# A change to a kernel

A Trainium2 kernel in Tile for eight cores. Each change is traced through the code before it is run; then its result is given, and at the end why.

## The inputs

From the reference program:

~~~python
kernel_name = 'mk_perceiver_d1_seqx_r4_9c0083'
~~~

The reference program's inputs, by name, type and shape, before any split over the cores:

~~~text
x: bfloat16 [2, 256, 256]
ctx_1024: bfloat16 [2, 4096, 256]
L0_xattn_w_q: bfloat16 [256, 1024]
L0_xattn_w_k: bfloat16 [256, 1024]
L0_xattn_w_v: bfloat16 [256, 1024]
L0_xattn_w_o: bfloat16 [1024, 256]
L0_attn_Wq: bfloat16 [256, 1024]
L0_attn_Wkv: bfloat16 [256, 2048]
L0_attn_Wo: bfloat16 [1024, 256]
L0_attn_pre_proj: bfloat16 [16, 16]
L0_attn_post_proj: bfloat16 [16, 16]
L0_attn_mem_k: bfloat16 [16, 16, 64]
L0_attn_mem_v: bfloat16 [16, 16, 64]
L0_ffn_w_gate: bfloat16 [768, 256]
L0_ffn_w_up: bfloat16 [768, 256]
L0_ffn_w_down: bfloat16 [256, 768]
~~~

## The kernel

This version passes the check below. Parts that the changes do not touch are left out, as marked.

~~~python
from concourse import bass, mybir
from concourse.libnrt import (
    PhysicalAddress,
    get_dma_mask_from_physical,
    logical_to_physical_core_id,
)
BF = mybir.dt.bfloat16
F32 = mybir.dt.float32
I16 = mybir.dt.int16
U16 = mybir.dt.uint16
ALU = mybir.AluOpType
ACTF = mybir.ActivationFunctionType
AX = mybir.AxisListType
POOL = mybir.EngineType.Pool
ALL8 = [list(range(8))]
QMAX = 32767.0
SAFE = 60.0
def input_shard_spec():
    grp = ("core_b", "hbm")
    all8 = ("core_a", "core_b", "hbm")
    return {
        "x": ("core_a", None, None),
        "ctx_1024": ("core_a", "hbm", None),
        "L0_xattn_w_q": (None, grp),
        "L0_xattn_w_k": (None, grp),
        "L0_xattn_w_v": (None, grp),
        "L0_ffn_w_gate": (all8, None),
        "L0_ffn_w_up": (all8, None),
        "L0_ffn_w_down": (all8, None),
    }
def _peers(arm):
    me = arm.logical % 8
    base = arm.logical - me
    out = []
    for r in range(8):
        phys = logical_to_physical_core_id(base + r, arm.node_id_4, trn_type="TRN2")
        out.append((r, phys, PhysicalAddress.from_phys(phys)))
    return me, int(arm) % 128, out
def _engine_sets(src, peers, wanted):
    legal = {r: get_dma_mask_from_physical(src, phys) for r, phys, _ in peers if r in wanted}
    far = [r for r in wanted if legal[r] != 0xFFFF]
# ... lines 42 to 55 left out
    return masks
def _transfer(mask, src, dst, pa, sem):
    return bass.RemoteDMATransfer(
        dma_engine_mask=mask,
        srcs=[src],
        dsts=[bass.Dst(dst, rid=pa.rid, pnc=pa.pnc, write_sem=sem)],
    )
def kernel(tc, ins, outs):
# ... lines 64 to 67 left out
    V, S, T, G, SP = nc.vector, nc.scalar, nc.tensor, nc.gpsimd, nc.sync
    r_v = V.partition_id() % 4
    r_sp = SP.partition_id() % 4
    with tc.sbuf_pool(name="main", bufs=1) as mp:
        ctxn = mp.tile([128, 16, 256], BF, name="ctxn")
        cv = ctx[0].rearrange("(p c) d -> p c d", c=16)
        xt = mp.tile([128, 2, 256], BF, name="xt")
        wq = mp.tile([128, 2, 256], BF, name="wq")
        wk = mp.tile([128, 2, 256], BF, name="wk")
        wv = mp.tile([128, 2, 256], BF, name="wv")
        SP.dma_start(out=xt[:], in_=x[0].rearrange("(c p) d -> p c d", p=128))
        S.dma_start(out=ctxn[:, 0:4, :], in_=cv[:, 0:4, :])
        SP.dma_start(out=wk[:], in_=ins["L0_xattn_w_k"][:, :].rearrange("(c p) n -> p c n", p=128))
        S.dma_start(out=ctxn[:, 4:8, :], in_=cv[:, 4:8, :])
# ... lines 82 to 85 left out
        wgu = mp.tile([96, 2, 256], BF, name="wgu")
        SP.dma_start(out=wgu[:, 0, :], in_=ins["L0_ffn_w_gate"][:, :])
        SP.dma_start(out=wgu[:, 1, :], in_=ins["L0_ffn_w_up"][:, :])
        wdn = mp.tile([32, 768], BF, name="wdn")
        SP.dma_start(out=wdn[:], in_=ins["L0_ffn_w_down"][:, :])
        idb = mp.tile([128, 128], BF, name="idb")
        G.memset(idb[:], 0.0)
        G.affine_select(out=idb[:], in_=idb[:], compare_op=ALU.not_equal, fill=1.0, base=0,
                        pattern=[[-1, 128]], channel_multiplier=1)
        mhalf = mp.tile([128, 2], F32, name="mhalf")
        G.memset(mhalf[:], -0.5)
        warm = mp.tile([128, 2], F32, name="warm")
        S.activation(warm[:], mhalf[:], ACTF.Exp)
        VA = mp.tile([128, 32, 4, 65], BF, name="VA")
        ctxT = mp.tile([128, 4, 2, 512], BF, name="ctxT")
        ctxR = [mp.tile([128, 2, 2, 512], BF, name=f"ctxR{h}") for h in range(2)]
        def layernorm(src, dst, tag):
            p, n = src[0].shape[0], len(src)
            st = mp.tile([p, n, 6], F32, name=f"st{tag}")
            mv = mp.tile([p, n, 2], F32, name=f"mv{tag}")
            ve = mp.tile([p, n], F32, name=f"ve{tag}")
            rs = mp.tile([p, n], F32, name=f"rs{tag}")
            for k in range(n):
                V.bn_stats(out=st[:, k, :], in_=src[k])
                V.bn_aggr(out=mv[:, k, :], in_=st[:, k, :])
            V.tensor_scalar(ve[:], mv[:, :, 1], 1e-5, None, ALU.add)
            G.tensor_tensor(rs[:], ve[:], mhalf[0:p, 0:n], ALU.pow)
            def apply(k):
                V.tensor_scalar(dst[k], src[k], mv[:, k, 0:1], rs[:, k : k + 1], ALU.subtract, ALU.mult)
            return apply
        KT = mp.tile([128, 2, 4096], BF, name="KT")
        qT = mp.tile([128, 2, 256], BF, name="qT")
        xn = mp.tile([128, 2, 256], BF, name="xn")
        xnT = mp.tile([128, 2, 256], BF, name="xnT")
        on = mp.tile([128, 2, 4, 64], BF, name="on")
        oT = [mp.tile([128, 2, 128], BF, name=f"oT{t}") for t in range(2)]
        wTg = mp.tile([128, 4, 96], BF, name="wTg")
        wTd = mp.tile([128, 6, 32], BF, name="wTd")
        oT_all = [mp.tile([128, 4, 2, 128], BF, name=f"oT_all{t}") for t in range(2)]
        wt_all_gu = mp.tile([128, 4, 8, 96], BF, name="wt_all_gu")
        wt_all_d = mp.tile([128, 8, 6, 32], BF, name="wt_all_d")
        mx_all = mp.tile([5, 8], F32, name="mx_all")
        yall = mp.tile([64, 8, 256], BF, name="yall")
        sg = mp.tile([96, 2, 8], F32, name="sg")
        rg = mp.tile([96, 2, 8], F32, name="rg")
        tg = mp.tile([96, 2, 8, 32], F32, name="tg")
        qg = mp.tile([96, 2, 8, 32], I16, name="qg")
        dg = mp.tile([96, 2, 8, 32], BF, name="dg")
        sd = mp.tile([32, 24], F32, name="sd")
        rd = mp.tile([32, 24], F32, name="rd")
        td = mp.tile([32, 24, 32], F32, name="td")
        qd = mp.tile([32, 24, 32], I16, name="qd")
        dd = mp.tile([32, 24, 32], BF, name="dd")
# ... lines 139 to 155 left out
        wo = mp.tile([128, 8, 256], BF, name="wo")
        aWq = mp.tile([128, 2, 1024], BF, name="aWq")
        aWkv = mp.tile([128, 2, 2048], BF, name="aWkv")
        aWo = mp.tile([128, 8, 256], BF, name="aWo")
        preE = mp.tile([128, 16], BF, name="preE")
        postE = mp.tile([128, 16], BF, name="postE")
        memk = mp.tile([16, 16, 64], BF, name="memk")
        memv = mp.tile([128, 16, 64], BF, name="memv")
        xown = mp.tile([64, 256], BF, name="xown")
        idf = mp.tile([128, 128], F32, name="idf")
        KT2 = mp.tile([128, 8, 272], BF, name="KT2")
        V2 = mp.tile([96, 3, 1024], BF, name="V2")
        xT2 = mp.tile([128, 2, 272], BF, name="xT2")
        Qbd = mp.tile([128, 8, 8, 4, 8], BF, name="Qbd")
        Pm = mp.tile([128, 8, 288], BF, name="Pm")
        m8 = mp.tile([128, 8], F32, name="m8")
        BDpre = mp.tile([128, 16, 8], BF, name="BDpre")
        BDpost = mp.tile([128, 16, 8], BF, name="BDpost")
        m8s = mp.tile([128, 8], F32, name="m8s")
        i4 = mp.tile([128, 8], F32, name="i4")
        c4 = mp.tile([128, 8], F32, name="c4")
        q4 = mp.tile([128, 1], F32, name="q4")
        tpos = mp.tile([128, 35], F32, name="tpos")
        cm = mp.tile([128, 35], BF, name="cm")
        cmask = mp.tile([128, 32], BF, name="cmask")
        gate = []
        late = mybir.DependencyInfo(mybir.DependencyClass.Sync, mybir.DependencyReason.DATA)
        def late_pool():
            G.memset(memv[:], 0.0)
            G.tensor_copy(idf[:], idb[:])
            G.memset(yall[:], 0.0)
            G.memset(xT2[:, :, 0:16], 0.0)
            G.memset(Qbd[:], 0.0)
            G.memset(Pm[:], 0.0)
            G.iota(i4[:], pattern=[[4, 8]], base=0, channel_multiplier=0, allow_small_or_imprecise_dtypes=True)
            G.iota(tpos[:], pattern=[[1, 35]], base=-3, channel_multiplier=0, allow_small_or_imprecise_dtypes=True)
        def late_dma(**kw):
            tc.add_manual_dep(SP.dma_start(**kw).ins, gate[3].ins.name, late, reason="behind the ctx exchange")
        def late_loads():
            late_dma(out=wo[:], in_=ins["L0_xattn_w_o"][:, :].rearrange("(c p) n -> p c n", p=128))
            late_dma(out=aWq[:], in_=ins["L0_attn_Wq"][:, :].rearrange("(c p) n -> p c n", p=128))
            late_dma(out=aWkv[:], in_=ins["L0_attn_Wkv"][:, :].rearrange("(c p) n -> p c n", p=128))
            late_dma(out=aWo[:], in_=ins["L0_attn_Wo"][:, :].rearrange("(c p) n -> p c n", p=128))
            pre, post = ins["L0_attn_pre_proj"], ins["L0_attn_post_proj"]
            for src, dst in ((pre, preE), (post, postE)):
                late_dma(out=dst[:], in_=src[:, :].unsqueeze(1).broadcast_to([16, 8, 16]))
            late_dma(out=memk[:], in_=ins["L0_attn_mem_k"][:, :, :].rearrange("h m d -> m h d"))
            late_dma(out=memv[0:16, :, :], in_=ins["L0_attn_mem_v"][:, :, :].rearrange("h m d -> m h d"))
            late_dma(
                out=xown[:],
                in_=x[0].rearrange("(i r) d -> r i d", r=4)[bass.ds(r_sp, 1), :, :].rearrange("o i d -> (o i) d"),
            )
        def late_constants(bank):
            V.tensor_reduce(m8[:], idf[:].rearrange("p (h i) -> p i h", i=8), AX.X, ALU.add)
            V.tensor_scalar(m8s[:], m8[:], 0.125, None, ALU.mult)
            m8sb = m8s[:].unsqueeze(1).broadcast_to([128, 16, 8])
            m8b = m8[:].unsqueeze(1).broadcast_to([128, 16, 8])
            G.tensor_tensor(BDpre[:], preE[:].unsqueeze(2).broadcast_to([128, 16, 8]), m8sb, ALU.mult)
            G.tensor_tensor(BDpost[:], postE[:].unsqueeze(2).broadcast_to([128, 16, 8]), m8b, ALU.mult)
            V.tensor_tensor(c4[:], i4[:], m8[:], ALU.mult)
            V.tensor_reduce(q4[:], c4[:], AX.X, ALU.add)
            V.tensor_scalar(cm[:], tpos[:], q4[:], -1e30, ALU.is_gt, ALU.mult)
            V.tensor_copy(cmask[:], cm[:, bass.ds(3 - r_v, 32)])
            mk = bank.tile([128, 8, 16], BF, name="pj", tag="pj")
            for c in range(8):
                T.transpose(mk[:, c, :], memk[:, 2 * c : 2 * c + 2, :], idb[0:16, 0:16])
            V.tensor_copy(KT2[:, :, 0:16], mk[:])
        with (
            tc.psum_pool(name="ps_sc", bufs=2) as psc,
            tc.psum_pool(name="ps_acc", bufs=1) as pacc,
            tc.psum_pool(name="ps_pj", bufs=2) as ppj,
            tc.sbuf_pool(name="ptp", bufs=4) as ptp,
        ):
            kmx = mp.tile([128, 2, 8], BF, name="kmx")
            kbd = mp.tile([128, 2, 2], BF, name="kbd")
            qabs = mp.tile([128, 2, 256], BF, name="qabs")
            okc = mp.tile([128, 1], F32, name="okc")
            okj = mp.tile([128, 8], F32, name="okj")
            one1 = mp.tile([128, 1], F32, name="one1")
            flag = mp.tile([1, 1], mybir.dt.int32, name="flag")
            def bound_keys():
                G.memset(kbd[:], 0.0)
                for hf in range(2):
                    sl = slice(64 * hf, 64 * hf + 64)
                    V.tensor_reduce(kbd[sl, :, hf], kmx[sl, :, :], AX.X, ALU.max, apply_absolute_value=True)
                S.activation(qabs[:], qT[:], ACTF.Abs)
            def bound_check():
                bd = ppj.tile([128, 8], F32, name="pj", tag="pj")
                for q in range(2):
                    for pr in range(2):
                        o = 4 * q + 2 * pr
                        T.matmul(bd[:, o : o + 2], lhsT=qabs[:, pr, 128 * q : 128 * q + 128], rhs=kbd[:, pr, :],
                                 start=True, stop=True, skip_group_check=True)
                V.tensor_scalar(okj[:], bd[:], 8.0 * SAFE, None, ALU.is_le, ALU.add, accum_out=okc[:])
            def bound_flag():
                tot = ppj.tile([1, 1], F32, name="pj", tag="pj")
                T.matmul(tot[:], lhsT=okc[:], rhs=one1[:], start=True, stop=True)
                V.tensor_scalar(flag[:], tot[:], 1023.5, None, ALU.is_lt)
            def exact_softmax():
                ks = mp.tile([128, 4096], BF, name="ks")
                vs = mp.tile([128, 32, 65], BF, name="vs")
                qs = mp.tile([128, 128], BF, name="qs")
                ax = mp.tile([128, 8, 65], F32, name="ax")
                mj = mp.tile([128, 4], F32, name="mj")
                nm = mp.tile([128, 1], F32, name="nm")
                hm = mp.tile([128, 2], F32, name="hm")
                G.memset(hm[:], 0.0)
                for hf in range(2):
                    G.memset(hm[64 * hf : 64 * hf + 64, hf : hf + 1], 1.0)
                def score_block(j):
                    sc = psc.tile([128, 1024], F32, name="sc", tag="sc")
                    for b in range(2):
                        T.matmul(sc[:, 512 * b : 512 * b + 512], lhsT=qs[:],
                                 rhs=ks[:, 1024 * j + 512 * b : 1024 * j + 512 * b + 512],
                                 start=True, stop=True, skip_group_check=True)
                    return sc
                with tc.For_i(0, 8) as i:
                    pr, pq = i // 4, i // 2
                    hf = i % 2
                    V.tensor_scalar(qs[:], qT[:].rearrange("p a (q n) -> p (a q) n", q=2)[:, bass.ds(pq, 1), :]
                                    .rearrange("p o n -> p (o n)"), hm[:, bass.ds(hf, 1)], None, ALU.mult)
                    V.tensor_copy(ks[:], KT[:, bass.ds(pr, 1), :].rearrange("p o n -> p (o n)"))
                    V.tensor_copy(vs[:], VA[:, :, bass.ds(pr * 2 + hf, 1), :].rearrange("p c o e -> p c (o e)"))
                    pa = ppj.tile([128, 65], F32, name="pj", tag="pj")
                    for j in range(4):
                        V.tensor_reduce(mj[:, j : j + 1], score_block(j)[:], AX.X, ALU.max)
                    V.tensor_reduce(nm[:], mj[:], AX.X, ALU.max)
                    V.tensor_scalar(nm[:], nm[:], -0.125, None, ALU.mult)
                    for j in range(4):
                        sc = score_block(j)
                        pe = ptp.tile([128, 1024], BF, name="pt", tag="pt")
                        S.activation(pe[:], sc[:], ACTF.Exp, bias=nm[:], scale=0.125)
                        tp = ppj.tile([128, 1024], BF, name="pj", tag="pj")
                        for c in range(8):
                            T.transpose(tp[:, 128 * c : 128 * c + 128], pe[:, 128 * c : 128 * c + 128], idb[:])
                        pt = ptp.tile([128, 1024], BF, name="pt", tag="pt")
                        V.tensor_copy(pt[:], tp[:])
                        for c in range(8):
                            T.matmul(pa[:], lhsT=pt[:, 128 * c : 128 * c + 128], rhs=vs[:, 8 * j + c, :],
                                     start=(j == 0 and c == 0), stop=(j == 3 and c == 7))
                    V.tensor_copy(ax[:, bass.ds(i, 1), :].rearrange("p o n -> p (o n)"), pa[:])
                for q in range(2):
                    for pr in range(2):
                        V.tensor_copy(acc[q][:, 2 * pr : 2 * pr + 2, :], ax[:, 4 * pr + 2 * q : 4 * pr + 2 * q + 2, :])
            def unit_src(u):
                h, o = u // 2, u % 2
                t = ctxT[:, h, :, :] if h < 4 else ctxR[(h - 4) // 2][:, h % 2, :, :]
                return lambda k, a, n: t[:, k, 256 * o + a : 256 * o + a + n]
            def k_proj(u, evac):
                src = unit_src(u)
                kp = ppj.tile([128, 2, 256], F32, name="pj", tag="pj")
                for pr in range(2):
                    for k in range(2):
                        T.matmul(kp[:, pr, :], lhsT=wk[:, k, 128 * pr : 128 * pr + 128], rhs=src(k, 0, 256),
                                 start=k == 0, stop=k == 1)
                gate.append(evac(KT[:, :, 256 * u : 256 * u + 256], kp[:]))
            def key_max(u):
                if u % 2:
                    V.tensor_reduce(kmx[:, :, u // 2], KT[:, :, 256 * u - 256 : 256 * u + 256], AX.X, ALU.max,
                                    apply_absolute_value=True)
            def v_proj(u, evac):
                src = unit_src(u)
                vp = ppj.tile([128, 2, 4, 64], F32, name="pj", tag="pj")
                for c in range(2):
                    for k in range(2):
                        T.matmul(vp[:, c, :, :], lhsT=src(k, 128 * c, 128), rhs=wv[:, k, :], start=k == 0, stop=k == 1)
                evac(VA[:, 2 * u : 2 * u + 2, :, 0:64], vp[:])
            acc = [pacc.tile([128, 4, 65], F32, name=f"acc{q}") for q in range(2)]
            pts = {}
            def scores(ch):
                sc = psc.tile([128, 2, 2, 256], F32, name="sc", tag="sc")
                for pr in range(2):
                    for hf in range(2):
                        T.matmul(sc[:, hf, pr, :],
                                 lhsT=KT[64 * hf : 64 * hf + 64, pr, 128 * ch : 128 * ch + 128],
                                 rhs=qT[64 * hf : 64 * hf + 64, pr, :], start=True, stop=True,
                                 skip_group_check=True)
                pt = ptp.tile([128, 2, 2, 256], BF, name="pt", tag="pt")
                S.activation(pt[:], sc[:], ACTF.Exp, scale=0.125)
                pts[ch] = pt
            def pv(ch, qs=(0, 1)):
                pt = pts[ch]
                for q in qs:
                    for pr in range(2):
                        for hf in range(2):
                            h = 2 * pr + hf
                            T.matmul(acc[q][:, h, :], lhsT=pt[:, hf, pr, 128 * q : 128 * q + 128], rhs=VA[:, ch, h, :],
                                     start=(ch == 0 and h == 0), stop=(ch == 31), skip_group_check=True)
            def ctx_transpose(h, tp):
                for c in range(4):
                    for k in range(2):
                        T.transpose(tp[:, k, 128 * c : 128 * c + 128],
                                    ctxn[:, 4 * h + c, 128 * k : 128 * k + 128], idb[:])
            sched = {mybir.EngineType.PE, mybir.EngineType.DVE, mybir.EngineType.Activation}
            with tc.manual_schedule(engines=sched):
                xn_apply = layernorm([xt[:, k, :] for k in range(2)], [xn[:, k, :] for k in range(2)], "x")
                tq = [psc.tile([128, 2, 2, 512], BF, name="sc", tag="sc") for _ in range(2)]
# ... lines 353 to 358 left out
                k_proj(0, V.tensor_copy)
                tp = ppj.tile([128, 2, 256], BF, name="pj", tag="pj")
# ... lines 361 to 366 left out
                qp = ppj.tile([128, 2, 256], F32, name="pj", tag="pj")
# ... lines 368 to 384 left out
            G.memset(VA[:, :, :, 64:65], 1.0)
            G.memset(one1[:], 1.0)
            late_pool()
            with tc.manual_schedule(engines=sched):
                for u in range(1, 2):
                    k_proj(u, V.tensor_copy)
                key_max(1)
                for u in range(16):
                    scores(2 * u)
                    scores(2 * u + 1)
                    if u + 2 < 16:
                        k_proj(u + 2, V.tensor_copy)
                    if u == 0:
                        v_proj(0, V.tensor_copy)
                    if u == 1:
                        late_loads()
                    if u > 0:
                        pv(2 * u - 1)
                    if u + 1 < 16:
                        v_proj(u + 1, S.copy if u % 2 else V.tensor_copy)
                    if u > 0 and deq:
                        deq.pop(0)()
                    if u + 2 < 16:
                        key_max(u + 2)
                    if u == 10:
                        tp = ppj.tile([128, 576], BF, name="pj", tag="pj")
# ... lines 411 to 419 left out
                    if u == 12:
                        late_constants(ppj)
                    if u == 13:
                        bound_keys()
                    if u == 14:
                        bound_check()
                    if u < 15:
                        pv(2 * u)
                bound_flag()
                for q in range(2):
                    pv(30, (q,))
                    pv(31, (q,))
# ... lines 432 to 434 left out
            with tc.manual_schedule(engines=sched):
                rden = mp.tile([128, 2, 4], F32, name="rden")
                for q in range(2):
                    V.reciprocal(rden[:, q, :], acc[q][:, :, 64])
                    V.tensor_tensor(on[:, q, :, :], acc[q][:, :, 0:64],
                                    rden[:, q, :].unsqueeze(2).broadcast_to([128, 4, 64]), ALU.mult)
                for q in range(2):
                    tp = ppj.tile([128, 2, 128], BF, name="pj", tag="pj")
                    for pr in range(2):
                        T.transpose(tp[:, pr, :], on[:, q, 2 * pr : 2 * pr + 2, :], idb[:])
                    (V.tensor_copy if q else S.copy)(oT[q][:], tp[:])
        with tc.collective(replica_groups=ALL8, shared_outs=[wt_all_gu[:], wt_all_d[:]], sems=1, stream="w") as cc:
            (rw,) = cc.sems
            inc = 0
# ... lines 449 to 468 left out
        with tc.psum_pool(name="ps_x2", bufs=1) as px2, tc.psum_pool(name="ps2", bufs=7) as p2:
            def bank(shape, dt=F32):
                return p2.tile(shape, dt, name="bk", tag="bk")
            oTo = mp.tile([128, 8, 64], BF, name="oTo")
            xTo = mp.tile([128, 2, 64], BF, name="xTo")
            x1n = mp.tile([128, 2, 256], BF, name="x1n")
            negm = mp.tile([128, 8], F32, name="negm")
            ssum = mp.tile([128, 8], F32, name="ssum")
            rsum = mp.tile([128, 8], F32, name="rsum")
            BDg = mp.tile([128, 8, 128], BF, name="BDg")
            AT = mp.tile([96, 3, 8, 128], BF, name="AT")
            oT2 = [mp.tile([128, 4, 64], BF, name=f"oT2{i}") for i in range(2)]
            x2p = px2.tile([64, 256], F32, name="x2p")
            def k_half(t, i, evac):
                kp = bank([128, 4, 128])
                for c4 in range(4):
                    for k in range(2):
                        c = 4 * i + c4
                        T.matmul(kp[:, c4, :], lhsT=aWkv[:, k, 128 * c : 128 * c + 128],
                                 rhs=xT2[:, k, 16 + 128 * t : 144 + 128 * t], start=k == 0, stop=k == 1)
                evac(KT2[:, 4 * i : 4 * i + 4, 16 + 128 * t : 144 + 128 * t], kp[:])
            def v_block(jc, n):
                m = (96, 96, 80)[jc]
                vp = bank([96, 512])
                if jc == 0:
                    T.matmul(vp[0:m, :], lhsT=idb[:, 0:96], rhs=memv[:, 8 * n : 8 * n + 8, :], start=True, stop=False)
                for k in range(2):
                    T.matmul(vp[0:m, :], lhsT=xT2[:, k, 96 * jc : 96 * jc + m],
                             rhs=aWkv[:, k, 1024 + 512 * n : 1024 + 512 * n + 512],
                             start=(k == 0 and jc > 0), stop=k == 1)
                return lambda evac: evac(V2[0:m, jc, 512 * n : 512 * n + 512], vp[0:m, :])
            def dots(groups):
# ... lines 501 to 511 left out
                ds_ = mp.tile([128, o], BF, name=f"ds{groups[0]}")
                return spans, dp, ds_
            xps = {}
            def mix(spans, ds_):
                xp = bank(ds_.shape)
                T.matmul(xp[:], lhsT=BDpre[:], rhs=ds_[:], start=True, stop=False, skip_group_check=True)
                for g, o, n in spans:
                    T.matmul(xp[:, o + n - 32 : o + n], lhsT=idb[:], rhs=cmask[:], start=False,
                             stop=True, skip_group_check=True)
                    xps[g] = xp[:, o : o + n]
            def rowmax(g):
                V.tensor_reduce(negm[:, g : g + 1], xps[g], AX.X, ALU.max, negate=True)
            def expo(g):
                S.activation(Pm[:, g, 0 : 48 + 32 * g], xps[g], ACTF.Exp, bias=negm[:, g : g + 1],
                             accum_out=ssum[:, g : g + 1])
            def rden2(g, eng):
                V.reciprocal(rsum[:, g : g + 2], ssum[:, g : g + 2])
                for k in (g + 1, g):
                    eng.tensor_scalar(BDg[:, k, :], BDpost[:].rearrange("p k i -> p (k i)"), rsum[:, k : k + 1], None,
                                      ALU.mult)
            def attn_t(j0, j1, g0, g1, evac):
                ap = bank([96, j1 - j0, g1 - g0, 128])
                for jc in range(j0, j1):
                    for g in range(g0, g1):
                        T.matmul(ap[:, jc - j0, g - g0, :], lhsT=Pm[:, g, 96 * jc : 96 * jc + 96],
                                 rhs=BDg[:, g, :], start=True, stop=True, skip_group_check=True)
                evac(AT[:, j0:j1, g0:g1, :], ap[:])
            with tc.manual_schedule(engines=sched):
# ... lines 540 to 635 left out
                for c in range(8):
                    T.matmul(x2p[:], lhsT=oT2[c // 4][:, c % 4, :], rhs=aWo[:, c, :], start=False, stop=c == 7)
            hf32 = mp.tile([64, 1, 256], F32, name="hf32")
            layernorm([x2p[:]], [hf32[:, 0, :]], "x2")(0)
            wdv = wt_all_d[:].rearrange("p r c e -> p c r e")
            hTp = bank([128, 128])
            for k in range(2):
                T.transpose(hTp[:, 64 * k : 64 * k + 64], hf32[:, 0, 128 * k : 128 * k + 128], idf[0:64, 0:64])
            def gate_up(hT):
                gu = []
                for t in range(2):
                    pp = bank([128, 384])
                    for c in range(6):
                        for k in range(2):
                            w = wt_all_gu[:, 2 * t + k, :, :].rearrange("p r e -> p (r e)")
                            T.matmul(pp[:, 64 * c : 64 * c + 64], lhsT=w[:, 128 * c : 128 * c + 128],
                                     rhs=hT[:, 64 * k : 64 * k + 64], start=k == 0, stop=k == 1)
                    gu.append(pp)
                return gu
            st5 = mp.tile([128, 5], F32, name="st5")
            hT0 = mp.tile([128, 128], BF, name="hT0")
            V.tensor_copy(hT0[:], hTp[:])
            V.tensor_reduce(st5[:, 0:1], hTp[:], AX.X, ALU.max, apply_absolute_value=True)
            g0p, u0p = gate_up(hT0)
            th0 = mp.tile([128, 384], F32, name="th0")
            ag = mp.tile([128, 384], F32, name="ag")
            au = mp.tile([128, 384], F32, name="au")
            sl0 = mp.tile([128, 384], F32, name="sl0")
            pr0 = mp.tile([128, 384], F32, name="pr0")
            S.activation(th0[:], g0p[:], ACTF.Tanh, scale=0.5)
            S.activation(ag[:], g0p[:], ACTF.Abs)
            S.activation(au[:], u0p[:], ACTF.Abs)
# ... lines 668 to 673 left out
            mp5 = bank([5, 128])
            T.transpose(mp5[:], st5[:], idf[:])
            m5 = mp.tile([5, 1], F32, name="m5")
            V.tensor_reduce(m5[:], mp5[:], AX.X, ALU.max)
            with tc.collective(replica_groups=ALL8, shared_outs=[mx_all[:]], sems=1, stream="m") as cc:
                (rm,) = cc.sems
# ... lines 680 to 686 left out
            gm = mp.tile([5, 1], F32, name="gm")
            V.tensor_reduce(gm[:], mx_all[:], AX.X, ALU.max)
            bp = bank([128, 5])
            T.matmul(bp[:], lhsT=gm[:].broadcast_to([5, 128]), rhs=idf[0:5, 0:5], start=True, stop=True)
            sv = mp.tile([128, 5], F32, name="sv")
            iv = mp.tile([128, 5], F32, name="iv")
            V.tensor_scalar(sv[:, 0:3], bp[:, 0:3], 1.0 / QMAX, 1e-12, ALU.mult, ALU.max)
            V.tensor_scalar(sv[:, 3:5], bp[:, 3:5], 0.5 / QMAX, 1e-12, ALU.mult, ALU.max)
            V.reciprocal(iv[:], sv[:])
            s_h, s_u, s_g, s_2, s_o = (sv[:, k : k + 1] for k in range(5))
            i_h, i_u, i_g, i_2, i_o = (iv[:, k : k + 1] for k in range(5))
            hi = mp.tile([128, 128], I16, name="hi")
            V.tensor_scalar(hi[:], hTp[:], i_h, None, ALU.mult)
            hT1 = mp.tile([128, 128], BF, name="hT1")
            V.tensor_scalar(hT1[:], hi[:], s_h, None, ALU.mult)
            k4 = mp.tile([128, 3], F32, name="k4")
# ... lines 703 to 706 left out
            gi = mp.tile([128, 384], I16, name="gi")
            th1 = mp.tile([128, 384], F32, name="th1")
            su = mp.tile([128, 384], U16, name="su")
            ui = mp.tile([128, 384], I16, name="ui")
            g2 = mp.tile([128, 384], I16, name="g2")
            oi = mp.tile([128, 384], I16, name="oi")
            ob = mp.tile([128, 384], BF, name="ob")
# ... lines 714 to 726 left out
            x2s = mp.tile([64, 256], F32, name="x2s")
            S.copy(x2s[:], x2p[:])
            ysb = mp.tile([64, 256], BF, name="ysb")
# ... lines 730 to 742 left out
~~~

## The check

Each version is built for the chip and then run in the instruction-level simulator with its race detector on. The run must end, and the outputs must be finite and agree with the reference within bounds. A version can fail by a data race, a semaphore race, a deadlock, NaN or inf, wrong values, a read of memory that it has not written, or a refusal by the build. The simulator fills memory that was never written with NaN and refuses most reads of bytes that still belong to an earlier tile. Tile gives a tile its slot at its first write; tiles of one tag take their slots in the order in which the code first writes them, while other ready work may be reordered; a deadlock over slots is found when the kernel is built.

## Change 1, to the kernel above

~~~diff
--- before.py
+++ after.py
@@ -14,6 +14,7 @@
 POOL = mybir.EngineType.Pool
 ALL8 = [list(range(8))]
 QMAX = 32767.0
+DIRECT = (4, 5, 12, 13, 14, 15)
 SAFE = 60.0
 def input_shard_spec():
     grp = ("core_b", "hbm")
@@ -94,9 +95,13 @@
                         pattern=[[-1, 128]], channel_multiplier=1)
         mhalf = mp.tile([128, 2], F32, name="mhalf")
         G.memset(mhalf[:], -0.5)
+        pid4 = mp.tile([128, 4], F32, name="pid4")
+        pid1 = mp.tile([128, 1], F32, name="pid1")
+        G.memset(pid4[:], 0.0)
+        V.tensor_copy(pid1[:], pid4[:, bass.ds(r_v, 1)])
         warm = mp.tile([128, 2], F32, name="warm")
         S.activation(warm[:], mhalf[:], ACTF.Exp)
-        VA = mp.tile([128, 32, 4, 65], BF, name="VA")
+        VA = mp.tile([128, 32, 4, 64], BF, name="VA")
         ctxT = mp.tile([128, 4, 2, 512], BF, name="ctxT")
         ctxR = [mp.tile([128, 2, 2, 512], BF, name=f"ctxR{h}") for h in range(2)]
         def layernorm(src, dst, tag):
@@ -117,7 +122,6 @@
         qT = mp.tile([128, 2, 256], BF, name="qT")
         xn = mp.tile([128, 2, 256], BF, name="xn")
         xnT = mp.tile([128, 2, 256], BF, name="xnT")
-        on = mp.tile([128, 2, 4, 64], BF, name="on")
         oT = [mp.tile([128, 2, 128], BF, name=f"oT{t}") for t in range(2)]
         wTg = mp.tile([128, 4, 96], BF, name="wTg")
         wTd = mp.tile([128, 6, 32], BF, name="wTd")
@@ -224,27 +228,29 @@
             tc.psum_pool(name="ps_sc", bufs=2) as psc,
             tc.psum_pool(name="ps_acc", bufs=1) as pacc,
             tc.psum_pool(name="ps_pj", bufs=2) as ppj,
-            tc.sbuf_pool(name="ptp", bufs=4) as ptp,
+            tc.sbuf_pool(name="ptp", bufs=6) as ptp,
+            tc.sbuf_pool(name="psum", bufs=3) as psum_,
         ):
-            kmx = mp.tile([128, 2, 8], BF, name="kmx")
-            kbd = mp.tile([128, 2, 2], BF, name="kbd")
+            kmx = mp.tile([128, 24], F32, name="kmx")
+            kjunk = mp.tile([128, 2, 512], BF, name="kjunk")
+            kbd = mp.tile([128, 2], BF, name="kbd")
             qabs = mp.tile([128, 2, 256], BF, name="qabs")
             okc = mp.tile([128, 1], F32, name="okc")
             okj = mp.tile([128, 8], F32, name="okj")
             one1 = mp.tile([128, 1], F32, name="one1")
+            ones64 = mp.tile([128, 64], BF, name="ones64")
             flag = mp.tile([1, 1], mybir.dt.int32, name="flag")
             def bound_keys():
                 G.memset(kbd[:], 0.0)
                 for hf in range(2):
                     sl = slice(64 * hf, 64 * hf + 64)
-                    V.tensor_reduce(kbd[sl, :, hf], kmx[sl, :, :], AX.X, ALU.max, apply_absolute_value=True)
-                S.activation(qabs[:], qT[:], ACTF.Abs)
+                    V.tensor_reduce(kbd[sl, hf : hf + 1], kmx[sl, :], AX.X, ALU.max, apply_absolute_value=True)
             def bound_check():
                 bd = ppj.tile([128, 8], F32, name="pj", tag="pj")
                 for q in range(2):
                     for pr in range(2):
                         o = 4 * q + 2 * pr
-                        T.matmul(bd[:, o : o + 2], lhsT=qabs[:, pr, 128 * q : 128 * q + 128], rhs=kbd[:, pr, :],
+                        T.matmul(bd[:, o : o + 2], lhsT=qabs[:, pr, 128 * q : 128 * q + 128], rhs=kbd[:],
                                  start=True, stop=True, skip_group_check=True)
                 V.tensor_scalar(okj[:], bd[:], 8.0 * SAFE, None, ALU.is_le, ALU.add, accum_out=okc[:])
             def bound_flag():
@@ -259,6 +265,10 @@
                 mj = mp.tile([128, 4], F32, name="mj")
                 nm = mp.tile([128, 1], F32, name="nm")
                 hm = mp.tile([128, 2], F32, name="hm")
+                rx = mp.tile([128, 8], F32, name="rx")
+                xx = mp.tile([128, 8, 64], F32, name="xx")
+                V.memset(vs[:, :, 64:65], 1.0)
+                V.memset(den[:], 1.0)
                 G.memset(hm[:], 0.0)
                 for hf in range(2):
                     G.memset(hm[64 * hf : 64 * hf + 64, hf : hf + 1], 1.0)
@@ -275,7 +285,7 @@
                     V.tensor_scalar(qs[:], qT[:].rearrange("p a (q n) -> p (a q) n", q=2)[:, bass.ds(pq, 1), :]
                                     .rearrange("p o n -> p (o n)"), hm[:, bass.ds(hf, 1)], None, ALU.mult)
                     V.tensor_copy(ks[:], KT[:, bass.ds(pr, 1), :].rearrange("p o n -> p (o n)"))
-                    V.tensor_copy(vs[:], VA[:, :, bass.ds(pr * 2 + hf, 1), :].rearrange("p c o e -> p c (o e)"))
+                    V.tensor_copy(vs[:, :, 0:64], VA[:, :, bass.ds(pr * 2 + hf, 1), :].rearrange("p c o e -> p c (o e)"))
                     pa = ppj.tile([128, 65], F32, name="pj", tag="pj")
                     for j in range(4):
                         V.tensor_reduce(mj[:, j : j + 1], score_block(j)[:], AX.X, ALU.max)
@@ -294,33 +304,38 @@
                             T.matmul(pa[:], lhsT=pt[:, 128 * c : 128 * c + 128], rhs=vs[:, 8 * j + c, :],
                                      start=(j == 0 and c == 0), stop=(j == 3 and c == 7))
                     V.tensor_copy(ax[:, bass.ds(i, 1), :].rearrange("p o n -> p (o n)"), pa[:])
+                V.reciprocal(rx[:], ax[:, :, 64])
+                V.tensor_tensor(xx[:], ax[:, :, 0:64], rx[:].unsqueeze(2).broadcast_to([128, 8, 64]), ALU.mult)
                 for q in range(2):
                     for pr in range(2):
-                        V.tensor_copy(acc[q][:, 2 * pr : 2 * pr + 2, :], ax[:, 4 * pr + 2 * q : 4 * pr + 2 * q + 2, :])
+                        T.transpose(accT[:, pr, 128 * q : 128 * q + 128], xx[:, 4 * pr + 2 * q : 4 * pr + 2 * q + 2, :],
+                                    idf[:])
             def unit_src(u):
                 h, o = u // 2, u % 2
                 t = ctxT[:, h, :, :] if h < 4 else ctxR[(h - 4) // 2][:, h % 2, :, :]
                 return lambda k, a, n: t[:, k, 256 * o + a : 256 * o + a + n]
-            def k_proj(u, evac):
+            def k_proj(u):
                 src = unit_src(u)
                 kp = ppj.tile([128, 2, 256], F32, name="pj", tag="pj")
                 for pr in range(2):
                     for k in range(2):
                         T.matmul(kp[:, pr, :], lhsT=wk[:, k, 128 * pr : 128 * pr + 128], rhs=src(k, 0, 256),
                                  start=k == 0, stop=k == 1)
-                gate.append(evac(KT[:, :, 256 * u : 256 * u + 256], kp[:]))
-            def key_max(u):
+                gate.append(V.tensor_scalar(KT[:, :, 256 * u : 256 * u + 256], kp[:], 1.0, None, ALU.mult, ALU.max,
+                                            accum_out=kmx[:, u : u + 1]))
+            def key_min(u):
                 if u % 2:
-                    V.tensor_reduce(kmx[:, :, u // 2], KT[:, :, 256 * u - 256 : 256 * u + 256], AX.X, ALU.max,
-                                    apply_absolute_value=True)
+                    V.tensor_scalar(kjunk[:], KT[:, :, 256 * u - 256 : 256 * u + 256], 1.0, None, ALU.mult, ALU.min,
+                                    accum_out=kmx[:, 16 + u // 2 : 17 + u // 2])
             def v_proj(u, evac):
                 src = unit_src(u)
                 vp = ppj.tile([128, 2, 4, 64], F32, name="pj", tag="pj")
                 for c in range(2):
                     for k in range(2):
                         T.matmul(vp[:, c, :, :], lhsT=src(k, 128 * c, 128), rhs=wv[:, k, :], start=k == 0, stop=k == 1)
-                evac(VA[:, 2 * u : 2 * u + 2, :, 0:64], vp[:])
-            acc = [pacc.tile([128, 4, 65], F32, name=f"acc{q}") for q in range(2)]
+                evac(VA[:, 2 * u : 2 * u + 2, :, :], vp[:])
+            accT = pacc.tile([128, 2, 256], F32, name="accT")
+            den = pacc.tile([128, 2, 256], F32, name="den")
             pts = {}
             def scores(ch):
                 sc = psc.tile([128, 2, 2, 256], F32, name="sc", tag="sc")
@@ -333,14 +348,24 @@
                 pt = ptp.tile([128, 2, 2, 256], BF, name="pt", tag="pt")
                 S.activation(pt[:], sc[:], ACTF.Exp, scale=0.125)
                 pts[ch] = pt
-            def pv(ch, qs=(0, 1)):
+            def pv(ch):
                 pt = pts[ch]
-                for q in qs:
-                    for pr in range(2):
-                        for hf in range(2):
-                            h = 2 * pr + hf
-                            T.matmul(acc[q][:, h, :], lhsT=pt[:, hf, pr, 128 * q : 128 * q + 128], rhs=VA[:, ch, h, :],
-                                     start=(ch == 0 and h == 0), stop=(ch == 31), skip_group_check=True)
+                for pr in range(2):
+                    for hf in range(2):
+                        T.matmul(accT[64 * hf : 64 * hf + 64, pr, :], lhsT=VA[:, ch, 2 * pr + hf, :],
+                                 rhs=pt[:, hf, pr, :], start=(ch == 0 and pr == 0), stop=(ch == 31),
+                                 skip_group_check=True)
+            sums, dens = {}, []
+            def presum(u, eng):
+                sums[u] = psum_.tile([128, 2, 2, 256], BF, name="sm", tag="sm")
+                eng.tensor_tensor(sums[u][:], pts[2 * u][:], pts[2 * u + 1][:], ALU.add)
+            def row_sums(u, last=False):
+                for src in [sums[u]] if u in sums else [pts[2 * u], pts[2 * u + 1]]:
+                    end = last and src is not pts[2 * u]
+                    for hf in range(2):
+                        T.matmul(den[64 * hf : 64 * hf + 64, :, :], lhsT=ones64[:], rhs=src[:, hf, :, :],
+                                 start=not dens, stop=end, skip_group_check=True)
+                    dens.append(u)
             def ctx_transpose(h, tp):
                 for c in range(4):
                     for k in range(2):
@@ -356,7 +381,7 @@
                 S.copy(ctxT[:, 1, :, :], tq[0][:, 1, :, :])
                 xn_apply(0)
                 xn_apply(1)
-                k_proj(0, V.tensor_copy)
+                k_proj(0)
                 tp = ppj.tile([128, 2, 256], BF, name="pj", tag="pj")
                 for t in range(2):
                     for k in range(2):
@@ -382,30 +407,37 @@
                             _transfer(mask, ctxT[:, 2 * h : 2 * h + 2, :, :], ctxR[h][:], pa, cc.sems[h].sem)])
                 for h in range(2):
                     cc.wait_inc(cc.sems[h], 16, acquire=[ctxR[h][:]])
-            G.memset(VA[:, :, :, 64:65], 1.0)
+            G.memset(ones64[:], 1.0)
             G.memset(one1[:], 1.0)
             late_pool()
             with tc.manual_schedule(engines=sched):
-                for u in range(1, 2):
-                    k_proj(u, V.tensor_copy)
-                key_max(1)
+                k_proj(1)
+                key_min(1)
                 for u in range(16):
                     scores(2 * u)
+                    if u >= 13:
+                        pv(2 * u - 2)
                     scores(2 * u + 1)
                     if u + 2 < 16:
-                        k_proj(u + 2, V.tensor_copy)
-                    if u == 0:
-                        v_proj(0, V.tensor_copy)
+                        k_proj(u + 2)
                     if u == 1:
                         late_loads()
+                        S.activation(qabs[:], qT[:], ACTF.Abs)
+                    v_proj(u, S.copy if u % 2 and u < 8 else V.tensor_copy)
+                    if u + 2 < 16:
+                        key_min(u + 2)
+                    if u not in DIRECT:
+                        presum(u, G)
                     if u > 0:
+                        if u < 13:
+                            pv(2 * u - 2)
                         pv(2 * u - 1)
-                    if u + 1 < 16:
-                        v_proj(u + 1, S.copy if u % 2 else V.tensor_copy)
+                        if u - 1 in DIRECT:
+                            row_sums(u - 1)
+                    if u > 1 and u - 2 not in DIRECT:
+                        row_sums(u - 2)
                     if u > 0 and deq:
                         deq.pop(0)()
-                    if u + 2 < 16:
-                        key_max(u + 2)
                     if u == 10:
                         tp = ppj.tile([128, 576], BF, name="pj", tag="pj")
                         for t in range(2):
@@ -419,30 +451,21 @@
                         V.tensor_copy(wTd[:], tp[:, 384:576].rearrange("p (t e) -> p t e", e=32))
                     if u == 12:
                         late_constants(ppj)
-                    if u == 13:
+                    if u == 14:
                         bound_keys()
-                    if u == 14:
+                    if u == 15:
                         bound_check()
-                    if u < 15:
-                        pv(2 * u)
                 bound_flag()
-                for q in range(2):
-                    pv(30, (q,))
-                    pv(31, (q,))
+                pv(30)
+                pv(31)
+                row_sums(15, last=True)
             unsafe = nc.values_load(flag[0:1, 0:1], min_val=0, max_val=1)
             with tc.If(unsafe > 0):
                 exact_softmax()
             with tc.manual_schedule(engines=sched):
-                rden = mp.tile([128, 2, 4], F32, name="rden")
-                for q in range(2):
-                    V.reciprocal(rden[:, q, :], acc[q][:, :, 64])
-                    V.tensor_tensor(on[:, q, :, :], acc[q][:, :, 0:64],
-                                    rden[:, q, :].unsqueeze(2).broadcast_to([128, 4, 64]), ALU.mult)
-                for q in range(2):
-                    tp = ppj.tile([128, 2, 128], BF, name="pj", tag="pj")
-                    for pr in range(2):
-                        T.transpose(tp[:, pr, :], on[:, q, 2 * pr : 2 * pr + 2, :], idb[:])
-                    (V.tensor_copy if q else S.copy)(oT[q][:], tp[:])
+                for t in range(2):
+                    ts = slice(128 * t, 128 * t + 128)
+                    V.tensor_tensor(oT[t][:], accT[:, :, ts], den[:, :, ts], ALU.divide)
         with tc.collective(replica_groups=ALL8, shared_outs=[wt_all_gu[:], wt_all_d[:]], sems=1, stream="w") as cc:
             (rw,) = cc.sems
             inc = 0
~~~

### Trace

1. Hunks in order:
 - `DIRECT` constant.
 - `pid4`/`pid1`: SBUF tiles, one Pool memset, one Vector copy at `r_v`.
 - `VA` goes from 65 to 64 columns; `on` is dropped.
 - `ptp` goes from 4 to 6 slots; new SBUF pool `psum_` has 3 slots, tag `sm`.
 - `kmx` becomes [128, 24] F32; `kjunk`, `ones64` are new; `kbd` becomes [128, 2].
 - `bound_keys`/`bound_check` follow the new shapes.
 - `exact_softmax` normalises and transposes into `accT`, and sets `den` to 1.
 - `k_proj` evacuates with `accum_out`; `key_min` replaces `key_max`.
 - `acc[q]` becomes `accT` and `den` in `pacc`.
 - `pv` is turned over; `presum` and `row_sums` are new.
 - The loop is reordered; the tail becomes one divide per `t`.

2. `pid4`: `G.memset(pid4[:], 0.0)` comes before the Vector copy of column `r_v`, 0 to 3 of 4. In bounds and written; `pid1` is never read.

3. PSUM banks: `sc` is 2*2*256*4 = 4096 bytes, two banks, two slots: 4. `accT` and `den` are 2048 bytes each: 2. `pj` has two slots of one bank: 2. The total is 8 of 8, as before.

4. `pv` flags. At ch 0, pr 0, `start` is true for hf 0 (partitions 0-63) and hf 1 (64-127), so each clears its own two quadrants of the `accT` bank. pr 1 finds clear bits and overwrites columns 256-511. From ch 1 everything adds. The Trainium skill's PSUM page says a start clears the bank only over the quadrants written, so hf 1 does not disturb hf 0. Operands: `VA[:, ch, h, :]` [128, 64] gives 64 output partitions, `pt[:, hf, pr, :]` 256 columns. Sound.

5. Does every `pv` run once, after its V block? `v_proj(u)` is in trip u. Trip 1 runs pv(0), pv(1); trip 7 runs 12, 13; trip 12 runs 22, 23. Trip 13 runs pv(24) between the scores and pv(25) later; trip 15 runs 28, 29; the tail 30, 31. Each reads VA chunks of the previous trip's `v_proj`. Complete.

6. `row_sums`: trip 2 takes 0 (start, `dens` empty for both hf), 3 takes 1, 4 takes 2, 5 takes 4 (direct) and 3, 6 takes 5. Trips 8 to 12 take 6 to 10, 13 takes 12 and 11, 14 takes 13, 15 takes 14, and the tail takes 15 with stop on its second source. All sixteen are counted once. `ones64` replicates each sum over 64 partitions, matching `accT`.

7. Slots. The pt of chunk 2u reuses that of 2u-6, pair u-3. Its last pair reader is in trip u-2, on PE, or the Pool `presum(u-3)`; both precede. `sm`: `presum(3)` needs slot 0, read by `row_sums(0)` in trip 2. No cycle appears. `pj` tiles are evacuated in trip order, with `S.copy` only for odd u below 8, after that trip's two Exps.

8. `kmx` columns: k_proj 0 to 15 fill columns 0-15; `key_min` at odd u 1 to 15 fills 16-23. The last are in trip 13 and `bound_keys` is in trip 14. Max and min together bound the absolute value; merging pr loosens the bound only towards the exact path. `qabs` is written in trip 1. `gate[3]` is k_proj(3), appended in trip 1 before `late_loads()`. The `accum_out` form is the one `okj` already uses.

9. Exact path: `vs[:, :, 64:65]` is set to 1 and columns 0-63 copied. `xx[:, 4*pr+2*q : ...]` transposes to partition 64*hf+e, the `accT` layout, F32 with `idf`. `den` is 1.0 there. Layout agrees.

10. Tail: `V.tensor_tensor(oT[t][:], accT[:, :, ts], den[:, :, ts], ALU.divide)`. Where do the operands live? `accT = pacc.tile(...)` and `den = pacc.tile(...)`, and `pacc` is `tc.psum_pool`. Both tensor inputs are in PSUM. The removed code multiplied PSUM `acc[q]` by SBUF `rden`, one PSUM input. The Trainium skill's PSUM page states that a VectorE instruction may take at most one tensor input from PSUM, and that a second one is read as zeros with no error. `den` is not a [P, 1] pointer scalar, so the exception does not cover it. The operand pair is against the hardware rule; executed as the chip does it, the divisor would be 0 and `oT` inf. No line copies `den` to SBUF first.

11. SBUF space. Growth: `ptp` +4096, `psum_` +6144, `kjunk` +2048, `xx` and `rx` about +2080, `kmx`, `ones64`, `pid` tiles about +256, less `on` 1024, `VA` 256 and `rden` 32: about 13312 bytes.
 Running sum of printed `mp` tiles, padded to 32 bytes:
 - through `idb` 15104; with `VA`, `ctxT`, `ctxR` and small tiles about 48288;
 - `KT` to `oT` 68768; to `wt_all_d` 83232; to `dd` 97920;
 - late weights through `aWo` 118400; to `Pm` 143872; to `cmask` 144864;
 - bound tiles 148320; exact-softmax tiles 165184;
 - second phase through the `ds` tiles (2560 if they cover all eight groups) about 179360; feed-forward tiles 196704.
 Adding 12288 + 6144 gives about 215136 bytes. The skill's SBUF page gives about 208 KiB usable, 212992. On the same sum the earlier version stood near 201824. So the new total passes the limit by about 2 KB if every `mp` tile holds its own bytes beside the two pools. Left-out lines could only add tiles; whether late `mp` tiles may reuse the pools' bytes is not shown, so this is a likely fault, not a certain one.

12. Pool `presum`: both inputs and output are SBUF BF tiles, legal for that engine. `V.memset(den[:], 1.0)` is a 4-byte PSUM write, legal.

13. Weighing: accumulation, slots and order close. The divide with two PSUM inputs is in the straight path on every schedule, and space is probably exceeded too; both are rules a build would enforce first. If the operand rule is not enforced at build, the page still has the divisor read as zeros; a lenient build and simulator would let it pass. The forecast is a refusal by the build.

Verdict before the run: the build refuses it (chance of passing: 27 in 100).

### Result

The version was refused by the build.

~~~text
AssertionError: tensor_tensor: in0 and in1 cannot both be in PSUM; an instruction reads at most one non-scalar input from PSUM (copy one to SBUF first)
~~~

## Trying a fix

Step 10 found this fault: the message's in0 and in1 are `accT[:, :, ts]` and `den[:, :, ts]`, both from `pacc`. The divisor must reach SBUF first; a reciprocal into a free `sm` slot does that and adds no bytes to step 11's total.

~~~diff
--- before.py
+++ after.py
@@ -464,7 +464,9 @@
                 exact_softmax()
             with tc.manual_schedule(engines=sched):
+                rden = psum_.tile([128, 2, 256], F32, name="sm", tag="sm")
+                V.reciprocal(rden[:], den[:])
                 for t in range(2):
                     ts = slice(128 * t, 128 * t + 128)
-                    V.tensor_tensor(oT[t][:], accT[:, :, ts], den[:, :, ts], ALU.divide)
+                    V.tensor_tensor(oT[t][:], accT[:, :, ts], rden[:, :, ts], ALU.mult)
         with tc.collective(replica_groups=ALL8, shared_outs=[wt_all_gu[:], wt_all_d[:]], sems=1, stream="w") as cc:
             (rw,) = cc.sems
~~~

Each multiply now has one PSUM input, `accT`, and one SBUF input. `rden` needs 2*256*4 = 2048 bytes, exactly an `sm` slot, and the earlier sums are consumed by `row_sums` on PE before the tail, so no slot cycle appears. After the exact path `den` is 1.0 and its reciprocal is 1.0. The main risk is the space total of step 11, about 215136 bytes against about 208 KiB, which the first refusal may have hidden. That estimate is uncertain, so passing remains more likely. Chance of passing: 73 in 100.

The patched version was refused by the build.

~~~text
ValueError: Not enough space for pool "psum" with 6 kb per partition, max_allocated=0 in MemoryType.SB. There was 3.5 kb per partition left
Pool allocated at kernel.py:232
~~~

### A second try, on top of the first

The operand refusal is gone; the first patch held, and the space fault of step 11 that it hid now shows. The message says pool "psum", the change's `psum_` with three 2048-byte `sm` slots, needs 6 kb per partition and 3.5 kb is left, so about 2560 bytes are missing. The change also added two `ptp` slots (4096), `kjunk` (2*512*2 = 2048) and `xx` (8*64*4 = 2048). A repair has to free more than 2560 bytes, best without dropping a slot: with two `sm` slots `presum(u)` would wait for `row_sums(u - 2)`, written after it. `kjunk` is never read and `ks` is used only in `exact_softmax`, after the last `key_min`, so one 8192-byte tile serves both. `xx` fits a `pt` slot exactly, and is written after the exact loop. Together these free 4096 bytes.

~~~diff
--- before.py
+++ after.py
@@ -233,5 +233,5 @@
         ):
             kmx = mp.tile([128, 24], F32, name="kmx")
-            kjunk = mp.tile([128, 2, 512], BF, name="kjunk")
+            kjunk = mp.tile([128, 4096], BF, name="kjunk")
             kbd = mp.tile([128, 2], BF, name="kbd")
             qabs = mp.tile([128, 2, 256], BF, name="qabs")
@@ -259,5 +259,5 @@
                 V.tensor_scalar(flag[:], tot[:], 1023.5, None, ALU.is_lt)
             def exact_softmax():
-                ks = mp.tile([128, 4096], BF, name="ks")
+                ks = kjunk
                 vs = mp.tile([128, 32, 65], BF, name="vs")
                 qs = mp.tile([128, 128], BF, name="qs")
@@ -267,5 +267,4 @@
                 hm = mp.tile([128, 2], F32, name="hm")
                 rx = mp.tile([128, 8], F32, name="rx")
-                xx = mp.tile([128, 8, 64], F32, name="xx")
                 V.memset(vs[:, :, 64:65], 1.0)
                 V.memset(den[:], 1.0)
@@ -305,4 +304,5 @@
                                      start=(j == 0 and c == 0), stop=(j == 3 and c == 7))
                     V.tensor_copy(ax[:, bass.ds(i, 1), :].rearrange("p o n -> p (o n)"), pa[:])
+                xx = ptp.tile([128, 8, 64], F32, name="pt", tag="pt")
                 V.reciprocal(rx[:], ax[:, :, 64])
                 V.tensor_tensor(xx[:], ax[:, :, 0:64], rx[:].unsqueeze(2).broadcast_to([128, 8, 64]), ALU.mult)
@@ -326,5 +326,6 @@
             def key_min(u):
                 if u % 2:
-                    V.tensor_scalar(kjunk[:], KT[:, :, 256 * u - 256 : 256 * u + 256], 1.0, None, ALU.mult, ALU.min,
+                    V.tensor_scalar(kjunk[:, 0:1024].rearrange("p (a n) -> p a n", a=2),
+                                    KT[:, :, 256 * u - 256 : 256 * u + 256], 1.0, None, ALU.mult, ALU.min,
                                     accum_out=kmx[:, 16 + u // 2 : 17 + u // 2])
             def v_proj(u, evac):
~~~

Freeing 4096 bytes against about 2560 missing leaves near 1.5 kb for rounding and for `psum_`. The shared tile is one tile to Tile, written on Vector in both roles, with PE reading it only inside `exact_softmax`; Tile adds the waits for these accesses, so order is kept. `xx` takes a `pt` slot inside the If, as the loop's own tiles do. What remains is a later fault that the build has not reached, such as a pool elsewhere or a slot deadlock; steps 4 to 7 speak against the latter. Chance of passing: 74 in 100.

The patched version passed the check.

The run confirms that both refusals are gone, though nothing ran on a chip. The patch cures both faults. It gives up the divide for each `t` for one reciprocal and a multiply for each `t`; the rest of what the change set out to do stays. The last run tested both space savings together; each frees 2048 bytes, less than the about 2560 that were missing. The second try says "`presum(u)` would wait for `row_sums(u - 2)`": with two slots that is true of u = 2, 3 and 8 to 11, while `presum(6)` and `presum(7)` would wait for the sums of 2 and 3.

## Why change 1 failed

The operand rule, which the Trainium skill's PSUM page also states, allows one VectorE instruction at most one non-scalar tensor input from PSUM. Before the change, the reciprocal of the row sums lay in an SBUF tile, `rden`, and that protected the multiply.

The second rule is that all pools live together must fit in the usable bytes of a partition. `main` uses `bufs=1` and gives each of its named tiles bytes of its own, those of `exact_softmax` included. The kernel before the change had narrower pools and no `psum_`.

On a chip. The build refuses this version, so no program exists and nothing reaches a chip.

The trace in hindsight. The forecast was right, by the real cause. Step 10 decided it: it traced both names to `pacc`, recalled that the removed `rden` lay in SBUF, and ruled out the scalar exception.

Step 11 is borne out as well. It called the space fault likely, not certain, and the first patched version, which added no bytes to its sum, was refused for space. It put the excess at about 2 KB; the message, in rounded figures, puts it at about 2560 bytes. So step 13 was right that space was exceeded too. The operand fault was reported first. The pass of the patched version supports steps 3 to 9 in the simulator only, and the run does not show whether the exact path was taken.

To carry over. When a normalising step is folded into one VectorE instruction, or a sum moves into a PSUM accumulator, trace each tensor input of that instruction to its pool: at most one non-scalar input may come from PSUM. When the same change adds slots or tiles, add up the SBUF bytes as well, since the first refusal can hide a second.
